# Order of the group loads, row-maximum writes and half stores in the sync engine's layer-0 attention step

A Trainium2 kernel in raw Bass, reviewed for correctness before it was run.

## The reference

~~~python
import numpy as np
import jax
import jax.numpy as jnp
def _softmax(x, axis=-1):
    return jax.nn.softmax(x, axis=axis)
def _gelu(x):
    return jax.nn.gelu(x, approximate=True)
def _silu(x):
    return jax.nn.silu(x)
def _sigmoid(x):
    return jax.nn.sigmoid(x)
def _layernorm(x, axis=-1, eps=1e-05):
    m = jnp.mean(x, axis=axis, keepdims=True)
    v = jnp.var(x, axis=axis, keepdims=True)
    return (x - m) / jnp.sqrt(v + eps)
def _scatter_add(tgt, idx, src, axis=0):
    return tgt.at[idx].add(src)
def _segment_sum(src, seg, n):
    return jax.ops.segment_sum(src, seg, n)
kernel_name = 'mk_recurrent_d2_jaxref_r8_b607f4'
def setup_inputs(seed: int=0):
    np.random.seed(seed)
    _w = jnp.asarray
    def _L0_attn_setup():
        import jax, jax.numpy as jnp
        import numpy as np
        B, N, D, H = (4, 256, 128, 16)
        HD = D // H
        key = jax.random.key(seed)
        k1, k2, k3 = jax.random.split(key, 3)
        scale = 1.0 / np.sqrt(D)
        return {'x': jax.random.normal(k1, (B, N, D), dtype=jnp.float32), 'w_qkv': jax.random.normal(k2, (D, 3 * D), dtype=jnp.float32) * scale, 'b_qkv': jnp.zeros((3 * D,), dtype=jnp.float32), 'w_proj': jax.random.normal(k3, (D, D), dtype=jnp.float32) * scale, 'b_proj': jnp.zeros((D,), dtype=jnp.float32)}
    _L0_attn_in = _L0_attn_setup()
    def _L0_ffn_setup():
        import jax, jax.numpy as jnp
        import numpy as np
        D = 128
        F = 352
        E = 8
        TOP_K = 2
        key = jax.random.key(seed)
        ks = jax.random.split(key, 6)
        std = 0.02
        x = jax.random.normal(ks[0], (2, 256, D), dtype=jnp.float32)
        router_w = jax.random.normal(ks[1], (D, E), dtype=jnp.float32) * std
        w1 = jax.random.normal(ks[2], (E, D, F), dtype=jnp.float32) * std
        v1 = jax.random.normal(ks[3], (E, D, F), dtype=jnp.float32) * std
        w2 = jax.random.normal(ks[4], (E, F, D), dtype=jnp.float32) * std
        bias = jnp.zeros((D,), dtype=jnp.float32)
        return {'x': x, 'router_w': router_w, 'w1': w1, 'v1': v1, 'w2': w2, 'bias': bias}
    _L0_ffn_in = _L0_ffn_setup()
    def _L1_attn_setup():
        import jax, jax.numpy as jnp
        import numpy as np
        B, L, D, H = (2, 256, 128, 16)
        d = D // H
        key = jax.random.key(seed)
        ks = jax.random.split(key, 6)
        X = jax.random.normal(ks[0], (B, L, D), dtype=jnp.float32)
        scale = 0.02
        Wq = scale * jax.random.normal(ks[1], (D, D), dtype=jnp.float32)
        Wk = scale * jax.random.normal(ks[2], (D, D), dtype=jnp.float32)
        Wv = scale * jax.random.normal(ks[3], (D, D), dtype=jnp.float32)
        Wc = scale * jax.random.normal(ks[4], (D, D), dtype=jnp.float32)
        Ltri = scale * jax.random.normal(ks[5], (H, d, d), dtype=jnp.float32)
        return {'X': X, 'Wq': Wq, 'Wk': Wk, 'Wv': Wv, 'Wc': Wc, 'Ltri': Ltri}
    _L1_attn_in = _L1_attn_setup()
    def _L1_ffn_setup():
        import jax, jax.numpy as jnp
        import numpy as np
        E, K = (8, 2)
        B, S, H, F = (2, 256, 128, 512)
        EPS = 1e-12
        def _expert_ffn(xf, Wi_e, bi_e, Wg_e, bg_e, Wo_e, bo_e, g_e, b_e):
            h = jax.nn.gelu(xf @ Wi_e + bi_e, approximate=False) * jax.nn.sigmoid(xf @ Wg_e + bg_e)
            r = xf + (h @ Wo_e + bo_e)
            mu = jnp.mean(r, axis=-1, keepdims=True)
            var = jnp.mean(jnp.square(r - mu), axis=-1, keepdims=True)
            return (r - mu) * jax.lax.rsqrt(var + EPS) * g_e + b_e
        key = jax.random.key(seed)
        ks = jax.random.split(key, 8)
        s = 0.02
        return {'x': jax.random.normal(ks[0], (B, S, H), jnp.float32), 'Wr': jax.random.normal(ks[1], (H, E), jnp.float32) * s, 'br': jnp.zeros((E,), jnp.float32), 'Wi': jax.random.normal(ks[2], (E, H, F), jnp.float32) * s, 'bi': jnp.zeros((E, F), jnp.float32), 'Wg': jax.random.normal(ks[3], (E, H, F), jnp.float32) * s, 'bg': jnp.zeros((E, F), jnp.float32), 'Wo': jax.random.normal(ks[4], (E, F, H), jnp.float32) * s, 'bo': jnp.zeros((E, H), jnp.float32), 'gamma': jnp.ones((E, H), jnp.float32), 'beta': jnp.zeros((E, H), jnp.float32)}
    _L1_ffn_in = _L1_ffn_setup()
    _d = {'L0_attn_x': _L0_attn_in['x'], 'L0_attn_w_qkv': _L0_attn_in['w_qkv'], 'L0_attn_b_qkv': _L0_attn_in['b_qkv'], 'L0_attn_w_proj': _L0_attn_in['w_proj'], 'L0_attn_b_proj': _L0_attn_in['b_proj'], 'L0_ffn_router_w': _L0_ffn_in['router_w'], 'L0_ffn_w1': _L0_ffn_in['w1'], 'L0_ffn_v1': _L0_ffn_in['v1'], 'L0_ffn_w2': _L0_ffn_in['w2'], 'L0_ffn_bias': _L0_ffn_in['bias'], 'L1_attn_Wq': _L1_attn_in['Wq'], 'L1_attn_Wk': _L1_attn_in['Wk'], 'L1_attn_Wv': _L1_attn_in['Wv'], 'L1_attn_Wc': _L1_attn_in['Wc'], 'L1_attn_Ltri': _L1_attn_in['Ltri'], 'L1_ffn_Wr': _L1_ffn_in['Wr'], 'L1_ffn_br': _L1_ffn_in['br'], 'L1_ffn_Wi': _L1_ffn_in['Wi'], 'L1_ffn_bi': _L1_ffn_in['bi'], 'L1_ffn_Wg': _L1_ffn_in['Wg'], 'L1_ffn_bg': _L1_ffn_in['bg'], 'L1_ffn_Wo': _L1_ffn_in['Wo'], 'L1_ffn_bo': _L1_ffn_in['bo'], 'L1_ffn_gamma': _L1_ffn_in['gamma'], 'L1_ffn_beta': _L1_ffn_in['beta']}
    _x0 = _d['L0_attn_x']
    _d['L0_attn_x'] = jax.random.normal(jax.random.fold_in(jax.random.key(seed), 1), (8, 512, 128), dtype=_x0.dtype)
    del _x0
    return _d
def reference(L0_attn_x, L0_attn_w_qkv, L0_attn_b_qkv, L0_attn_w_proj, L0_attn_b_proj, L0_ffn_router_w, L0_ffn_w1, L0_ffn_v1, L0_ffn_w2, L0_ffn_bias, L1_attn_Wq, L1_attn_Wk, L1_attn_Wv, L1_attn_Wc, L1_attn_Ltri, L1_ffn_Wr, L1_ffn_br, L1_ffn_Wi, L1_ffn_bi, L1_ffn_Wg, L1_ffn_bg, L1_ffn_Wo, L1_ffn_bo, L1_ffn_gamma, L1_ffn_beta):
    def _L0_attn_ref(x, w_qkv, b_qkv, w_proj, b_proj):
        import jax, jax.numpy as jnp
        import numpy as np
        B, N, D, H = (4, 256, 128, 16)
        HD = D // H
        b, n, c = x.shape
        h, hd = (H, HD)
        qkv = x @ w_qkv + b_qkv
        qkv = qkv.reshape(b, n, 3, h, hd)
        q = jnp.transpose(qkv[:, :, 0], (0, 2, 1, 3))
        k = jnp.transpose(qkv[:, :, 1], (0, 2, 1, 3))
        v = jnp.transpose(qkv[:, :, 2], (0, 2, 1, 3))
        attn = jnp.einsum('bhqd,bhkd->bhqk', q, k) * hd ** (-0.5)
        attn = jax.nn.softmax(attn, axis=-1)
        out = jnp.einsum('bhqk,bhkd->bhqd', attn, v)
        out = jnp.transpose(out, (0, 2, 1, 3)).reshape(b, n, c)
        return out @ w_proj + b_proj
    def _L0_ffn_ref(x, router_w, w1, v1, w2, bias):
        import jax, jax.numpy as jnp
        import numpy as np
        D = 128
        F = 352
        E = 8
        TOP_K = 2
        B, S, d = x.shape
        xt = x.reshape(B * S, d)
        scores = jax.nn.softmax(xt @ router_w, axis=-1)
        expert_weights, expert_idx = jax.lax.top_k(scores, TOP_K)
        h = jax.nn.gelu(jnp.einsum('td,edf->tef', xt, w1), approximate=False) * jnp.einsum('td,edf->tef', xt, v1)
        y = jnp.einsum('tef,efd->ted', h, w2)
        yk = jnp.take_along_axis(y, expert_idx[:, :, None], axis=1)
        out = jnp.sum(expert_weights[:, :, None] * yk, axis=1) + bias
        return out.reshape(B, S, d)
    def _L1_attn_ref(X, Wq, Wk, Wv, Wc, Ltri):
        import jax, jax.numpy as jnp
        import numpy as np
        B, L, D, H = (2, 256, 128, 16)
        d = D // H
        Bsz, Lq, Dm = X.shape
        Q = (X @ Wq.T).reshape(Bsz, Lq, H, d)
        K = (X @ Wk.T).reshape(Bsz, Lq, H, d)
        V = (X @ Wv.T).reshape(Bsz, Lq, H, d)
        KV = jnp.einsum('blhd,blhe->blhde', K, V)
        KVc = jnp.cumsum(KV, axis=1)
        Y = jnp.einsum('blhd,blhde->blhe', Q, KVc)
        mask = jnp.tril(jnp.ones((1, d, d), dtype=X.dtype))
        Lm = Ltri * mask
        Bm = Lm @ jnp.swapaxes(Lm, -2, -1)
        Y = jnp.einsum('hed,blhd->blhe', Bm, Y)
        Y = Y.reshape(Bsz, Lq, Dm)
        return Y @ Wc.T
    def _L1_ffn_ref(x, Wr, br, Wi, bi, Wg, bg, Wo, bo, gamma, beta):
        import jax, jax.numpy as jnp
        import numpy as np
        E, K = (8, 2)
        B, S, H, F = (2, 256, 128, 512)
        EPS = 1e-12
        def _expert_ffn(xf, Wi_e, bi_e, Wg_e, bg_e, Wo_e, bo_e, g_e, b_e):
            h = jax.nn.gelu(xf @ Wi_e + bi_e, approximate=False) * jax.nn.sigmoid(xf @ Wg_e + bg_e)
            r = xf + (h @ Wo_e + bo_e)
            mu = jnp.mean(r, axis=-1, keepdims=True)
            var = jnp.mean(jnp.square(r - mu), axis=-1, keepdims=True)
            return (r - mu) * jax.lax.rsqrt(var + EPS) * g_e + b_e
        b, s, h = x.shape
        T = b * s
        xf = x.reshape(T, h)
        probs = jax.nn.softmax(xf @ Wr + br, axis=-1)
        topw, topi = jax.lax.top_k(probs, K)
        topw = topw / jnp.sum(topw, axis=-1, keepdims=True)
        c = jnp.zeros((T, E), x.dtype).at[jnp.arange(T)[:, None], topi].set(topw)
        y = jax.vmap(_expert_ffn, in_axes=(None, 0, 0, 0, 0, 0, 0, 0, 0))(xf, Wi, bi, Wg, bg, Wo, bo, gamma, beta)
        out = jnp.einsum('te,eth->th', c, y)
        return out.reshape(b, s, h)
    x = L0_attn_x
    xn = _layernorm(x, axis=-1)
    s = _L0_attn_ref(xn, L0_attn_w_qkv, L0_attn_b_qkv, L0_attn_w_proj, L0_attn_b_proj)
    g = _silu(_L0_ffn_ref(xn, L0_ffn_router_w, L0_ffn_w1, L0_ffn_v1, L0_ffn_w2, L0_ffn_bias))
    x = x + s * g
    xn = _layernorm(x, axis=-1)
    s = _L1_attn_ref(xn, L1_attn_Wq, L1_attn_Wk, L1_attn_Wv, L1_attn_Wc, L1_attn_Ltri)
    g = _silu(_L1_ffn_ref(xn, L1_ffn_Wr, L1_ffn_br, L1_ffn_Wi, L1_ffn_bi, L1_ffn_Wg, L1_ffn_bg, L1_ffn_Wo, L1_ffn_bo, L1_ffn_gamma, L1_ffn_beta))
    x = x + s * g
    return x
_drawn_inputs = setup_inputs
def setup_inputs(seed=0):
    import zlib
    import numpy as np
    out = dict(_drawn_inputs(seed))
    spreads = {'L0_attn_b_qkv': (0.0, 0.8),
     'L0_attn_b_proj': (0.0, 0.8),
     'L0_ffn_bias': (0.0, 0.8),
     'L1_ffn_br': (0.0, 0.8),
     'L1_ffn_bi': (0.0, 0.8),
     'L1_ffn_bg': (0.0, 0.8),
     'L1_ffn_bo': (0.0, 0.8),
     'L1_ffn_gamma': (1.0, 0.6),
     'L1_ffn_beta': (0.0, 0.8)}
    factors = {'L0_attn_w_qkv': 8.0,
     'L0_attn_w_proj': 7.379,
     'L0_ffn_router_w': 8.0,
     'L0_ffn_w1': 8.0,
     'L0_ffn_v1': 8.0,
     'L0_ffn_w2': 8.0,
     'L1_attn_Wq': 8.0,
     'L1_attn_Wk': 8.0,
     'L1_attn_Wv': 8.0,
     'L1_attn_Wc': 8.0,
     'L1_attn_Ltri': 8.0,
     'L1_ffn_Wr': 8.0,
     'L1_ffn_Wi': 8.0,
     'L1_ffn_Wg': 8.0,
     'L1_ffn_Wo': 8.0}
    for name, (base, spread) in spreads.items():
        noise = np.random.default_rng([zlib.crc32(name.encode()), seed]).standard_normal(out[name].shape)
        drawn = base * np.exp(spread * noise) if base else spread * noise
        out[name] = jnp.asarray(drawn.astype(out[name].dtype))
    for name, factor in factors.items():
        out[name] = (out[name] * factor).astype(out[name].dtype)
    return out
~~~

## The kernel before

This version passed the check below.

Parts that the change does not touch are left out, as marked.

~~~python
from contextlib import ExitStack
import concourse.bass as bass
from concourse import mybir
F32 = mybir.dt.float32
F32R = mybir.dt.float32r
BF16 = mybir.dt.bfloat16
I32 = mybir.dt.int32
U32 = mybir.dt.uint32
ALU = mybir.AluOpType
ACT = mybir.ActivationFunctionType
AX = mybir.AxisListType.X
P = 128
EXPERTS = 8
SEQS = 8
SEQ = 512
QT = SEQ // P
TOK_TILES = SEQS * QT
HEADS = 16
HD = 8
GROUPS = 4
TILE = 512
TILES = 23
CHOICES = 2 * TOK_TILES
EPS_LN = 1e-5
EPS_EXPERT = 1e-12
def build(nc, x, w_qkv, b_qkv, w_proj, b_proj, router_w, w1, v1, w2, ffn_bias,
          Wq, Wk, Wv, Wc, Ltri, Wr, br, Wi, bi, Wg, bg, Wo, bo, gamma, beta, out):
    D = x.shape[2]
    F0 = w1.shape[2]
    F1 = Wi.shape[2]
    SCALE = float(HD) ** -0.5
    CH = [[(0, 128), (128, 128), (256, F0 - 256)], [(c * 128, 128) for c in range(F1 // 128)]]
    DX = D + 2
    slots_x = [nc.dram_tensor(f"slots_x{L}", [TILES * TILE, DX], F32, kind="Internal").ap() for L in range(2)]
    TOKENS, TOKEN_ROW = SEQS * SEQ, TILES * TILE
    token_y = nc.dram_tensor("token_y", [TOKEN_ROW + 2 * TOKENS, D], F32, kind="Internal").ap()
    halves_w = [nc.dram_tensor(f"halves_w{L}", [EXPERTS, P, 2, 2 * (F0, F1)[L]], F32, kind="Internal").ap()
                for L in range(2)]
    q_halves = nc.dram_tensor("q_halves", [SEQS, HEADS, 32, SEQ], F32, kind="Internal").ap()
    k_halves = nc.dram_tensor("k_halves", [SEQS, HEADS, 32, SEQ], F32, kind="Internal").ap()
    ctx = ExitStack()
    with ctx:
        def sb(name, shape, dt=F32):
            return ctx.enter_context(nc.sbuf_tensor(name, shape, dt))
        def sem(name):
            return ctx.enter_context(nc.semaphore(name))
        ps = ctx.enter_context(nc.psum_tensor("ps", [P, 8, 512], F32))
# ... lines 48 to 130 left out
        def stage():
            space = ExitStack()
            count = [0]
            def take(*shape, dt=F32):
                count[0] += 1
                return space.enter_context(nc.sbuf_tensor(f"stage{len(stages)}_{count[0]}", [P, *shape], dt)
# ... lines 137 to 141 left out
        NZ = TILES * TILE // P
        SLOT_PARTS = [(a, min(a + 12, NZ)) for a in range(0, NZ, 12)]
        N_SLOT = 16 * len(SLOT_PARTS)
        LOADS_AT, LOADS = 12 * SEQ, 8 * F1 + 14 * D + 8 * DX
# ... lines 146 to 158 left out
        vaug = take(2, QT, HEADS, 32)
        Ks = take_r(GROUPS, SEQ)
        Qs = take_r(GROUPS, SEQ)
        stages[-1].close()
        take, take_r = stage()
# ... lines 164 to 193 left out
        zg = take(2, QT, D)
        sg = take(2, QT, D)
        stages[-1].close()
        ld_x = [sem(f"ld_x{n}") for n in range(3)]
        ld_a = sem("ld_a")
        ld_b = sem("ld_b")
        zero_set = sem("zero_set")
        slots_zero = sem("slots_zero")
        pool_con = sem("pool_con")
        dve_chain = sem("dve_chain")
        pe_setup = sem("pe_setup")
        setup_ev = sem("setup_ev")
        two = lambda name: [sem(f"{name}{L}") for L in range(2)]
        veps_set, rstd_set, xn_set = two("veps_set"), two("rstd_set"), two("xn_set")
        tp_done, xhi_set, xlo_set = two("tp_done"), two("xhi_set"), two("xlo_set")
        logit_mm, z_set, e_set = two("logit_mm"), two("z_set"), two("e_set")
        hot_set, tot_mm, carry_set = two("hot_set"), two("tot_mm"), two("carry_set")
        pos_mm, pos_set, scattered = two("pos_mm"), two("pos_set"), two("scattered")
        row_set, ids_set, ids_now_set = sem("row_set"), two("ids_set"), two("ids_now_set")
        up_in = [[sem(f"up_in{L}{r}") for r in range(2)] for L in range(2)]
        xg_in = [[sem(f"xg_in{L}{r}") for r in range(2)] for L in range(2)]
        dn_in = [[sem(f"dn_in{L}{r}") for r in range(2)] for L in range(2)]
        vec_in = [sem(f"vec_in{r}") for r in range(2)]
        raw_in = [sem(f"raw_in{r}") for r in range(2)]
        raw_set = sem("raw_set")
        halves_stored = [sem(f"halves_stored{r}") for r in range(2)]
        gT_mm, ghi_set, glo_set = two("gT_mm"), two("ghi_set"), two("glo_set")
        gate_mm, up_mm, act_set = two("gate_mm"), two("up_mm"), two("act_set")
        h_set, down_mm, y_read = two("h_set"), two("down_mm"), two("y_read")
        xb_set, y_set = sem("xb_set"), (None, sem("y_set1"))
        est_chain, evar_set, erstd_set, xhat_set = (
            sem("est_chain"), sem("evar_set"), sem("erstd_set"), sem("xhat_set"))
        rows_go = sem("rows_go")
        shift_set = sem("shift_set")
        y_stored = [[sem(f"y_stored{L}{r}") for r in range(2)] for L in range(2)]
        gathered = [sem(f"gathered{n}") for n in range(4)]
        z_ready, silu_set, x_set = two("z_ready"), two("silu_set"), two("x_set")
        rows_weighted, gated_set = sem("rows_weighted"), sem("gated_set")
        stored = sem("stored")
        proj_mm, hi_set, lo_set, halves_out = (
            sem("proj_mm"), sem("hi_set"), sem("lo_set"), sem("halves_out"))
        group_in = [sem(f"group_in{r}") for r in range(2)]
        s_mm, max_set, nmT_mm, mhi_set, mlo_set, m_in = (
            sem("s_mm"), sem("max_set"), sem("nmT_mm"), sem("mhi_set"), sem("mlo_set"), sem("m_in"))
        ks_const = sem("ks_const")
        st_mm, exp_set, pv_mm, o_read, oT_mm, onorm_set = (
            sem("st_mm"), sem("exp_set"), sem("pv_mm"), sem("o_read"), sem("oT_mm"), sem("onorm_set"))
        rden_set = sem("rden_set")
        vT_mm, vT_set, vtp_mm, vaug_set = sem("vT_mm"), sem("vT_set"), sem("vtp_mm"), sem("vaug_set")
        vaug_const = sem("vaug_const")
        onT_mm, onT_set, out_mm, attn_set = sem("onT_mm"), sem("onT_set"), sem("out_mm"), sem("attn_set")
        xs_in = [sem(f"xs_in{n}") for n in range(4)]
        kv_even_set, kv_odd_set = sem("kv_even_set"), sem("kv_odd_set")
        qkv_mm, qkv_set, qT_mm, qT_set, state_mm, state_set = (
            sem("qkv_mm"), sem("qkv_set"), sem("qT_mm"), sem("qT_set"), sem("state_mm"), sem("state_set"))
        sum_mm, weigh_set, y1_set, y1T_mm, y1T_set, out1_mm, attn1_set = (
            sem("sum_mm"), sem("weigh_set"), sem("y1_set"), sem("y1T_mm"), sem("y1T_set"),
            sem("out1_mm"), sem("attn1_set"))
        def spread(ap, axis, shape):
            return ap.unsqueeze(axis).to_broadcast(shape)
        def seq_of(tile, b):
            return tile[:, b, :] if isinstance(b, int) else tile[:, bass.ds(b, 1), :].rearrange("p a n -> p (a n)")
        def rows_of(tile, b):
            return tile[:, b * QT:(b + 1) * QT, :] if isinstance(b, int) else tile[:, bass.ds(b * QT, QT), :]
        def split3(pe, out_ap, w_hi_ap, w_lo_ap, x_hi_ap, x_lo_ap, start=True, stop=True):
            pe.matmul(out_ap, w_hi_ap, x_hi_ap, start=start, stop=False)
            pe.matmul(out_ap, w_hi_ap, x_lo_ap, start=False, stop=False)
            return pe.matmul(out_ap, w_lo_ap, x_hi_ap, start=False, stop=stop)
        def steps(eng, step):
            class Now:
                def __init__(self, u):
                    self.main, self.tail = 0 <= u < 32, 1 <= u <= 32
                    self.max, self.load, self.low = 0 <= u + 2 < 32, 0 <= u + 3 < 32, 0 <= u + 1 < 32
                    self.next = u % GROUPS == 2 and -2 <= u < 24
                    self.halves = u % GROUPS == 3 and -1 <= u < 25
                    self.first = u < 1
                    self.even, self.tail_even, self.load_even = (n // GROUPS % 2 for n in (u, u - 1, u + 1))
            for u in range(-3, 1):
                step(u, u % GROUPS, u // GROUPS, Now(u))
            with eng.Fori(0, SEQS // 2 - 1) as b:
                for s in range(1, 9):
                    step(b * 8 + s, s % GROUPS, b * 2 + s // GROUPS, Now(s + 8))
            for u in range(25, 33):
                step(u, u % GROUPS, u // GROUPS, Now(u))
        def chunk_head(step, first=-4, end=0):
            for m in range(first, end):
                step(m, m, 0, lambda n, m=m: 0 <= m + n < TOK_TILES)
        def chunk_steps(eng, step):
            for m in range(0, 4):
                step(m, m, 0, lambda n, m=m: 0 <= m + n < TOK_TILES)
            with eng.Fori(0, TOK_TILES // 8 - 1) as k:
                for s in range(4, 12):
                    step(k * 8 + s, s, k, lambda n: True)
            for m in range(28, TOK_TILES + 3):
                step(m, m, 0, lambda n, m=m: 0 <= m + n < TOK_TILES)
        def load_output(eng, b, n):
            at = TOKEN_ROW + n * TOKENS + b * SEQ
            eng.dma_start(yg[:, b % 4, n, :, :], token_y[at:at + SEQ, :].rearrange("(t p) d -> p t d", p=P)
                          ).then_inc(gathered[b % 4], 16)
        def turned_bank(L, b):
            return b % 2 if L else (0, 1, 3, 4)[b % 4]
        def outer_product(eng, s):
            four = [P, HEADS, HD, HD]
            by_head = qkv[:, s % 4, :, :].rearrange("p n (h r) -> p n h r", r=HD)
            return eng.tensor_tensor(kv[:, s % 4, :, :, :], spread(by_head[:, 1, :, :], 2, four),
                                     spread(by_head[:, 2, :, :], 3, four), ALU.mult)
        def states_until(s, k):
            return k * 6 + 6 * (s // 8) + min(s % 8 + 1, 6)
        def chunk_of(s, k):
            return k * 2 + (s // 8 * 2 + s % 2), s % 8 // 2
        def bank_of(i):
            return 1 if i == 15 else i % 3
        def head_rows(tile, g, j):
            return tile[32 * j:32 * j + 32, g, :]
        def max_head(j):
            return (j + 2) % 4
        def read_before(i):
            return {0: -3, 1: 0, 2: -1, 15: 14}.get(i, i - 2)
        N_A, N_B = 4, 12
        X_PARTS = ((0, 2), (2, 4), (4, SEQS))
        PIECE = [(L, w, side, e) for L, pair in enumerate(((w1, v1), (Wi, Wg)))
                 for e in range(EXPERTS) for side, w in enumerate(pair)]
        PIECES = len(PIECE) // 2
        NDN = [2, 2]
        block = ctx.enter_context(nc.Block())
        @block.sync
        def _(sp):
            for n, (b0, b1) in enumerate(X_PARTS):
                sp.dma_start(xres[:, QT * b0:QT * b1, :],
                             x[b0:b1, :, :].rearrange("s (t p) d -> p (s t) d", p=P)).then_inc(ld_x[n], 16)
            sp.dma_start(wqkv[:, :], w_qkv).then_inc(ld_a, 16)
            sp.dma_start(bqkv_row[:, :], b_qkv.rearrange("(a n) -> a n", a=1)).then_inc(ld_a, 16)
            sp.dma_start(wrout[:, 0, :], router_w).then_inc(ld_a, 16)
            sp.dma_start(wrout[:, 1, :], Wr).then_inc(ld_a, 16)
            sp.wait_ge(vaug_const, 1)
            sp.dma_start(q_halves[:, :, 24:32, :].rearrange("b h r c -> (b h) (r c)"),
                         vaug.rearrange("p a t h r -> p (a t h r)")).then_inc(ld_b, 16)
            sp.dma_start(wproj[:, :], w_proj).then_inc(ld_b, 16)
            sp.dma_start(bproj_bc[:, :], b_proj.partition_broadcast(P)).then_inc(ld_b, 16)
            sp.dma_start(fbias_bc[:, :], ffn_bias.partition_broadcast(P)).then_inc(ld_b, 16)
            sp.dma_start(br_bc[:, :], br.partition_broadcast(P)).then_inc(ld_b, 16)
            for n, w in enumerate((Wq, Wk, Wv, Wc)):
                sp.dma_start(w4[:, n, :], w).then_inc(ld_b, 16)
            sp.dma_start(ltri[:, :], Ltri.rearrange("h e f -> (h e) f")).then_inc(ld_b, 16)
            nb = 4 * EXPERTS
            sp.dma_start(ebias_rows[0:nb, :], bi.rearrange("e (c p) -> (e c) p", p=P)).then_inc(ld_b, 16)
            sp.dma_start(ebias_rows[nb:2 * nb, :], bg.rearrange("e (c p) -> (e c) p", p=P)).then_inc(ld_b, 16)
            def max_rows(u, r, g):
                sp.wait_ge(mhi_set, u + 1)
                sp.wait_ge(mlo_set, u + 1)
                for row, src in ((24, m_hi), (25, m_lo)):
                    dst = Qs[row:P:32, g, :].bitcast(F32)
                    sp.dma_start(dst, src[:, r, :].bitcast(F32)).then_inc(m_in, 16)
            def store_halves(b):
                for o, dst in enumerate((k_halves, q_halves)):
                    sp.wait_ge(lo_set, b * 2 + (o + 1))
                    for n, half_rows in enumerate(((Hi, Lo, Hi), (Hi, Hi, Lo))[o]):
                        rows = (dst[b, :, 8 * n:8 * n + 8, :] if isinstance(b, int) else
                                dst[bass.ds(b, 1), :, 8 * n:8 * n + 8, :].rearrange("a h r n -> (a h) r n"))
                        sp.dma_start(rows, half_rows[:, 1 - o, :].bitcast(F32)).then_inc(halves_out, 16)
            def load_group(u, g, bw):
                if not (isinstance(u, int) and u < 1):
                    sp.wait_ge(st_mm, u * 16)
                sp.wait_ge(halves_out, bw * 96 + 96)
                g3 = (g + 3) % GROUPS
                def rows_of_heads(src, h0, h1, n):
                    rows = src[bw, h0:h1, 0:n, :] if isinstance(bw, int) else \
                        src[bass.ds(bw, 1), h0:h1, 0:n, :].rearrange("a h r n -> (a h) r n")
                    return rows.rearrange("h r n -> (h r) n")
                for j in range(4):
                    sp.dma_start(Ks[32 * j:32 * j + 24, g3, :].bitcast(F32),
                                 rows_of_heads(k_halves, 4 * g3 + j, 4 * g3 + j + 1, 24)).then_inc(group_in[g3 % 2], 16)
                sp.dma_start(Qs[:, g3, :].bitcast(F32),
                             rows_of_heads(q_halves, 4 * g3, 4 * g3 + 4, 32)).then_inc(group_in[g3 % 2], 16)
            def attend(u, g, b, now):
                if now.halves:
                    store_halves(b + 2)
                if now.low:
                    max_rows(u + 1, (g + 1) % 2, (g + 1) % GROUPS)
                if now.load:
                    load_group(u, g, b if g == 0 else b + 1)
            store_halves(0)
            sp.wait_ge(ld_b, 16 * N_B)
            sp.wait_ge(ks_const, GROUPS)
            steps(sp, attend)
            def expert_loads(L, first=False):
                nch = len(CH[L])
                F = (F0, F1)[L]
                down = (w2, Wo)[L]
                def expert_of(i):
                    return sp.value_load(eid[0:1, bass.ds(i, 1)], min_val=0, max_val=EXPERTS - 1)
                def load_up(i, r, e=None):
                    e = expert_of(i) if e is None else e
                    sp.dma_start(wu[:, r, :, 0:2 * F].bitcast(F32),
                                 halves_w[L][bass.ds(e, 1), :, :, :].rearrange("a p h n -> (a p) h n")
                                 ).then_inc(up_in[L][r], 16)
                def load_x(i, r, e=None):
                    sp.dma_start(xg[:, r, :, :].rearrange("p k d -> p (k d)"),
                                 slots_x[L][bass.ds(i * TILE, TILE), :].rearrange("(p k) d -> p (k d)", p=P)
                                 ).then_inc(xg_in[L][r], 16)
                    if L == 1 and e is not None:
                        load_bo(r, e)
                def load_bo(r, e):
                    sp.dma_start(bo_row[:, r, :], bo[bass.ds(e, 1), :].to_broadcast([P, D])).then_inc(xg_in[1][r], 16)
                def load_down(i, r, e=None):
                    e = expert_of(i) if e is None else e
                    wd = down[bass.ds(e, 1), :, :].rearrange("a f n -> (a f) n")
                    if L == 0:
                        sp.dma_start(wdn[:, r, 0:2, :],
                                     wd[0:2 * P, :].rearrange("(c p) n -> p c n", p=P)).then_inc(dn_in[L][r], 16)
                        sp.dma_start(wdn[0:F - 2 * P, r, 2, :], wd[2 * P:F, :]).then_inc(dn_in[L][r], 16)
                    else:
                        sp.dma_start(wdn[:, r, :, :],
                                     wd.rearrange("(c p) n -> p c n", p=P)).then_inc(dn_in[L][r], 16)
                        sp.dma_start(ebcol[:, r, :],
                                     ebias[:, bass.ds(e, 1), :].rearrange("p a n -> p (a n)")).then_inc(dn_in[L][r], 16)
                def load_vecs(i, r, e=None):
                    e = expert_of(i) if e is None else e
                    for n, w in enumerate((gamma, beta)):
                        sp.dma_start(vecs[:, r, n, :],
                                     w[bass.ds(e, 1), :].to_broadcast([P, D])).then_inc(vec_in[r], 16)
                def first_weights():
                    sp.wait_ge(pos_set[L], 2)
                    sp.wait_ge(halves_out, SEQS * 96)
                    for r in range(2):
                        sp.wait_ge(halves_stored[r], 16 * PIECES)
                    for i in range(2):
                        e = expert_of(i)
                        load_up(i, i, e)
                        load_down(i, i, e)
                        if L == 1:
                            load_bo(i, e)
                            load_vecs(i, i, e)
                if first:
                    first_weights()
                    return
                sp.wait_ge(scattered[L], 16 * CHOICES)
                for i in range(2):
                    load_x(i, i)
                def refill(i, r, down=True):
                    e1 = expert_of(i + 1) if down else None
                    e2 = expert_of(i + 2)
                    if down:
                        sp.wait_ge(down_mm[L], i * nch)
                        load_down(i + 1, 1 - r, e1)
                    sp.wait_ge(gT_mm[L], i + 1)
                    sp.wait_ge(ids_set[L], i + 1)
                    if L == 1:
                        sp.wait_ge(xb_set, i + 1)
                    load_x(i + 2, r, e2)
                    sp.wait_ge(up_mm[L], (i + 1) * nch)
                    load_up(i + 2, r, e2)
                    if L == 1 and down:
                        sp.wait_ge(y_set[1], i)
                        load_vecs(i + 1, 1 - r, e1)
                refill(0, 0, down=False)
                refill(1, 1)
                with sp.Fori(1, TILES // 2 - 1) as k:
                    refill(k * 2, 0)
                    refill(k * 2 + 1, 1)
                refill(TILES - 3, 0)
                sp.wait_ge(down_mm[L], (TILES - 2) * nch)
                load_down(TILES - 1, 0)
                if L == 1:
                    sp.wait_ge(y_set[1], TILES - 2)
                    load_vecs(TILES - 1, 0)
            def load_outputs(L):
                for r in range(2):
                    sp.wait_ge(y_stored[L][r], 64 * ((TILES + 1 - r) // 2))
                for b in range(SEQS):
                    if b >= 4:
                        sp.wait_ge(z_ready[L], b - 3)
                    load_output(sp, b, 0)
            def store_out(b):
                sp.wait_ge(x_set[1], b + 1)
                sp.dma_start(out[b, :, :].rearrange("(t p) d -> p t d", p=P),
                             xres[:, QT * b:QT * (b + 1), :]).then_inc(stored, 16)
            expert_loads(0, first=True)
            expert_loads(0)
            load_outputs(0)
            def load_chunk(m, s, k, now):
                if now(4):
                    if now(0):
                        sp.wait_ge(qkv_mm, m + 1)
                    b, c = chunk_of(s + 4, k)
                    for n, src in enumerate((xT_hi, xT_lo)):
                        sp.dma_start(xs[:, s % 4, n, :].bitcast(F32),
                                     seq_of(src, b)[:, c * P:(c + 1) * P].bitcast(F32)).then_inc(xs_in[s % 4], 16)
            sp.wait_ge(xlo_set[1], 2)
            chunk_head(load_chunk)
            sp.wait_ge(xlo_set[1], SEQS)
            chunk_steps(sp, load_chunk)
            expert_loads(1, first=True)
            expert_loads(1)
            load_outputs(1)
            for b in range(SEQS):
                store_out(b)
            sp.wait_ge(stored, 16 * SEQS)
        @block.gpsimd
        def _(pool):
            def fill(ap, value):
                pool.memset(ap, value).then_inc(pool_con, 1)
            fill(ident[:, :], 0.0)
            fill(before[:, :], 1.0)
            fill(ones_b[:, :], 1.0)
            fill(before64[:, :], 1.0)
            fill(ones64[:, :], 1.0)
            fill(causal[:, :], 1.0)
            fill(before8[:, :, :], 1.0)
            fill(half[:, :], -0.5)
            fill(one_row[:, :], 1.0)
            fill(kmask[:, :], 1.0)
            pool.wait_ge(pool_con, 10)
            def keep(ap, pattern, base, mult, op=ALU.is_ge, fill_with=0.0):
                pool.affine_select(out=ap, in_=ap, compare_op=op, fill=fill_with, base=base,
                                   pattern=pattern, channel_multiplier=mult).then_inc(pool_con, 1)
            keep(ident[:, :], [[-1, P]], 0, 1, ALU.not_equal, 1.0)
            keep(before[:, :], [[1, P]], -1, -1)
            keep(before64[:, :], [[1, CHOICES]], -1, -1)
            keep(causal[:, :], [[1, P]], 0, -1)
            keep(before8[:, :, :], [[1, EXPERTS], [-1, EXPERTS]], -1, 0)
            pool.iota(key8[:, :], [[-1, EXPERTS]], base=EXPERTS, channel_multiplier=0,
                      allow_small_or_imprecise_dtypes=True).then_inc(pool_con, 1)
            pool.iota(thr[:, :], [[TILE, EXPERTS]], base=0, channel_multiplier=0,
                      allow_small_or_imprecise_dtypes=True).then_inc(pool_con, 1)
            pool.iota(tile_no[:, :], [[1, TILES]], base=0, channel_multiplier=0,
                      allow_small_or_imprecise_dtypes=True).then_inc(pool_con, 1)
            keep(kmask[:, :], [[-32, 4]], -24, 1)
            pool.wait_ge(pool_con, 19)
            keep(kmask[:, :], [[32, 4]], 25, -1)
            def clear(n):
                a, b = SLOT_PARTS[n]
                pool.memset(zeros[:, a:b, :], 0.0).then_inc(zero_set, 1)
            clear(0)
            def empty_slots():
                pool.wait_ge(halves_out, 96)
                pool.wait_ge(zero_set, len(SLOT_PARTS))
                pool.iota(zeros[:, :, D:D + 1], [[1, NZ], [0, 1]], base=0, channel_multiplier=NZ,
                          allow_small_or_imprecise_dtypes=True).then_inc(zero_set, 1)
                pool.wait_ge(zero_set, len(SLOT_PARTS) + 1)
                for a, b in SLOT_PARTS:
                    pool.dma_start(slots_x[0].rearrange("(p a) d -> p a d", p=P)[:, a:b, :],
                                   zeros[:, a:b, :]).then_inc(slots_zero, 16)
            def copy_slots():
                for n, (a, b) in enumerate(SLOT_PARTS):
                    pool.wait_ge(slots_zero, N_SLOT + 16 * n)
                    pool.dma_start(slots_x[1].rearrange("(p a) d -> p (a d)", p=P)[:, a * DX:b * DX],
                                   slots_x[0].rearrange("(p a) d -> p (a d)", p=P)[:, a * DX:b * DX]
                                   ).then_inc(slots_zero, 16)
            links = [26]
            def link(ins):
                ins.then_inc(pool_con, 1)
                links[0] += 1
                pool.wait_ge(pool_con, links[0])
            def routing():
                W3 = [P, CHOICES, EXPERTS]
# ... lines 550 to 575 left out
            def load_piece(n):
                L, w, side, e = PIECE[n]
                F = (F0, F1)[L]
# ... lines 579 to 598 left out
            def outer(m):
                pool.wait_ge(qkv_set, m + 1)
                if m >= 4:
                    pool.wait_ge(sum_mm, m - 3)
                outer_product(pool, m).then_inc(kv_odd_set if m % 2 else kv_even_set, 1)
            def token_root(L, b):
                t = slice(b * QT, (b + 1) * QT)
# ... lines 606 to 611 left out
            def norm_and_scatter(L):
                if L == 0:
                    pool.wait_ge(slots_zero, 2 * N_SLOT)
                else:
                    pool.wait_ge(xn_set[1], SEQS)
                    for m in (0, 1, 2):
# ... lines 618 to 640 left out
            def experts(L):
# ... lines 642 to 651 left out
                def rows_of_tile(i, r):
                    pool.wait_ge(ids_set[L], i + 1)
                    if not (isinstance(i, int) and i < 2):
                        pool.wait_ge(y_stored[L][r], (i - r) * 32)
                    pool.tensor_copy(ids_now[:, r, :], ids[:, i, :] if isinstance(i, int) else
                                     ids[:, bass.ds(i, 1), :].rearrange("p a q -> p (a q)")).then_inc(ids_now_set[L], 1)
                def scatter(i, r, part=range(4)):
                    if 0 in part:
                        pool.wait_ge(ids_now_set[L], i + 1)
                    if L == 0:
                        pool.wait_ge(y_read[0], i + 1)
                    else:
                        pool.wait_ge(rows_weighted, i * 4 + (part[-1] + 1))
                    pool.sem_inc(rows_go, 1)
# ... lines 666 to 723 left out
        def _(pe):
# ... lines 725 to 797 left out
            def attend(u, g, b, now):
                v, g2 = u + 2, (g + 2) % GROUPS
                for t in range(4):
                    if isinstance(u, int) and u == 0 and t == 0:
# ... lines 802 to 808 left out
                    for j in range(4):
# ... lines 810 to 823 left out
                        if j == 2 and t == 0 and now.tail:
                            output(u - 1, (g + 3) % GROUPS, 3, now.tail_even)
                        if j == 2 and t >= 1 and now.main:
                            if t == 1:
# ... lines 828 to 830 left out
                            output(u, g, t - 1, now.even)
                    if t == 0 and now.low:
                        pe.wait_ge(max_set, (u + 2) * 16)
                        if now.halves:
# ... lines 835 to 847 left out
                    if t == 1 and now.tail:
                        if now.low:
                            pe.wait_ge(mhi_set, u + 2)
                            pe.wait_ge(mlo_set, u + 2)
                        else:
                            pe.wait_ge(onorm_set, u - 1)
                        pe.wait_ge(o_read, u)
# ... lines 855 to 862 left out
                    if t == 2:
# ... lines 864 to 867 left out
                        if g == 0 and now.tail:
# ... lines 869 to 871 left out
                            mm.then_inc(onT_mm, 1)
                        if g == 3 and now.load:
                            if now.tail:
                                pe.wait_ge(onorm_set, u)
                            elif now.low:
                                pe.wait_ge(mhi_set, u + 2)
                                pe.wait_ge(mlo_set, u + 2)
                            split3(pe, ps[:, 6, :], wq_hi[:, 2, :], wq_lo[:, 2, :], seq_of(xT_hi, b + 1),
                                   seq_of(xT_lo, b + 1)).then_inc(vT_mm, 1)
                    if t == 3:
# ... lines 882 to 884 left out
                        if g == 0 and now.tail:
# ... lines 886 to 889 left out
                            mm.then_inc(out_mm, 1)
                        if g == 3 and now.load:
                            pe.wait_ge(vT_set, b + 2)
                            for q in range(QT):
# ... lines 894 to 907 left out
            def experts(L):
                F = (F0, F1)[L]
# ... lines 910 to 932 left out
                def down(i, r, f, k, fresh=False):
                    n, par = i * nch + f, (r * nch + f) % 2
                    M = CH[L][f][1]
# ... lines 936 to 962 left out
            def chunk(m, s, k, now):
# ... lines 964 to 979 left out
                if now(0):
                    if s % 2 == 0:
                        pe.wait_ge(kv_even_set, k * 4 + (s // 2 + 1))
                    else:
                        pe.wait_ge(kv_odd_set, k * 4 + (s // 2 + 1))
                    if now(-2):
# ... lines 986 to 1029 left out
        def _(act):
# ... lines 1031 to 1042 left out
            def attend(u, g, b, now):
                for t in range(4):
                    for j in range(4):
# ... lines 1046 to 1060 left out
                        if (t, j) == (0, 3) and now.tail:
                            act.wait_ge(pv_mm, u * 4)
                            act.activation(o_sb, ps[:, 5, :], copy_f).then_inc(o_read, 1)
                        if (t, j) == (0, 3) and now.low:
                            act.wait_ge(nmT_mm, u + 2)
                            if not (isinstance(u, int) and u + 1 < 2):
                                act.wait_ge(m_in, u * 32)
                            act.activation(m_hi[:, (g + 1) % 2, :], ps[0:16, 6, 0:P], copy_f).then_inc(mhi_set, 1)
                        if (t, j) == (2, 3) and now.next:
                            high_half(b + 2, 0, 6)
                        if (t, j) == (2, 3) and g == 3 and now.load:
                            act.wait_ge(vT_mm, b + 2)
                            act.activation(vT, ps[:, 6, :], ident_f, bias=cols[:, 2:3]).then_inc(vT_set, 1)
# ... lines 1074 to 1076 left out
                        if (t, j) == (3, 3) and now.next:
                            high_half(b + 2, 1, 6)
                        if (t, j) == (3, 3) and g == 3 and now.load:
                            act.wait_ge(vtp_mm, b + 2)
                            act.activation(vaug[:, now.load_even, :, :, 0:HD],
                                           ps[:, 6, :].rearrange("p (t h r) -> p t h r", t=QT, r=HD),
                                           copy_f).then_inc(vaug_set, 1)
            def experts(L):
# ... lines 1085 to 1088 left out
                def tile(i, r, k, first=False, last=False):
                    for f in range(nch):
# ... lines 1091 to 1096 left out
                        if L == 0:
                            act.activation(gact[0:M, par, :], ps[0:M, 1 + 2 * par, :], ACT.Gelu).then_inc(act_set[L], 1)
                        else:
                            act.activation(gact[:, par, :], ps[:, 1 + 2 * par, :], ACT.Gelu,
                                           bias=ebcol[:, r, f:f + 1])
# ... lines 1102 to 1124 left out
            def chunk(m, s, k, now):
                if now(-3):
                    b, c = chunk_of(s - 3, k)
                    t = b * QT + c
                    act.wait_ge(out1_mm, m - 2)
                    act.activation(attn[:, t, :] if isinstance(t, int) else
                                   attn[:, bass.ds(t, 1), :].rearrange("p a d -> p (a d)"),
                                   ps[:, 5, P:2 * P], copy_f).then_inc(attn1_set, 1)
# ... lines 1133 to 1169 left out
            for b in range(SEQS + 1):
                if b < SEQS:
                    normed(0, b)
                if b == 0:
                    act.wait_ge(setup_ev, 1)
                if b < GROUPS:
                    act.activation(Ks[:, b, :], krows[:, :].to_broadcast([P, SEQ]), copy_f).then_inc(ks_const, 1)
                if b == 4:
# ... lines 1178 to 1207 left out
        def _(dve):
# ... lines 1209 to 1348 left out
            def attend(u, g, b, now):
                gt, v = (g + 3) % GROUPS, u + 2
                for t in range(4):
                    for j in range(4):
# ... lines 1353 to 1360 left out
                        if isinstance(u, int) and u == -1 and (t, j) == (2, 1):
                            dve.wait_ge(e_set[0], 2)
                            first_tiles()
                            tile_experts().then_inc(hot_set[0], 1)
                        if (t, j) == (1, 0) and now.low:
                            dve.wait_ge(mhi_set, u + 2)
                            dve.wait_ge(nmT_mm, u + 2)
# ... lines 1368 to 1388 left out
            def experts(L):
                nch = len(CH[L])
                def low_rows(i, r):
# ... lines 1392 to 1395 left out
                    dve.tensor_copy(wrow[:, r, :], xg[:, r, :, D + 1])
                    dve.tensor_copy(ids[:, i, :] if isinstance(i, int) else
                                    ids[:, bass.ds(i, 1), :].rearrange("p a q -> p (a q)"),
                                    xg[:, r, :, D]).then_inc(ids_set[L], 1)
# ... lines 1400 to 1455 left out
                def tile(i, r, k, first=False, last=False):
                    for f in range(nch):
# ... lines 1458 to 1461 left out
                        if L == 0:
                            dve.wait_ge(up_mm[L], n + 1)
                            dve.tensor_tensor(hT[0:M, par, :], ps[0:M, 2 + 2 * par, :], gact[0:M, par, :],
                                              ALU.mult).then_inc(h_set[L], 1)
                        else:
                            dve.scalar_tensor_tensor(hT[:, par, :], gsig[:, par, :], 1.0, gact[:, par, :],
                                                     ALU.add, ALU.mult).then_inc(h_set[L], 1)
# ... lines 1469 to 1586 left out
_INS = ['L0_attn_x', 'L0_attn_w_qkv', 'L0_attn_b_qkv', 'L0_attn_w_proj', 'L0_attn_b_proj', 'L0_ffn_router_w',
# ... lines 1588 to 1590 left out
def kernel(**inputs):
# ... lines 1592 to 1596 left out
    for name in _INS:
        a = np.ascontiguousarray(inputs[name])
        arrays[f"in_{name}"] = a
        args.append(nc.dram_tensor(f"in_{name}", a.shape, mybir.dt.from_np(a.dtype), kind="ExternalInput").ap())
    shape = inputs['L0_attn_x'].shape
    args.append(nc.dram_tensor("out_x", shape, F32, kind="ExternalOutput").ap())
# ... lines 1603 to 1606 left out
~~~

## The change

In each attention step the sync engine now issues the Ks/Qs prefetch for the group three units ahead first, then writes the row-maximum rows for the next unit, then stores the projected halves of a later sequence. The prefetch no longer sits behind the waits on `mhi_set`, `mlo_set` and `lo_set`, so its transfers can start as soon as the slot is free. The set of transfers, their semaphores and their own waits stay the same.

~~~diff
--- before.py
+++ after.py
@@ -365,14 +365,14 @@
                                  rows_of_heads(k_halves, 4 * g3 + j, 4 * g3 + j + 1, 24)).then_inc(group_in[g3 % 2], 16)
                 sp.dma_start(Qs[:, g3, :].bitcast(F32),
                              rows_of_heads(q_halves, 4 * g3, 4 * g3 + 4, 32)).then_inc(group_in[g3 % 2], 16)
             def attend(u, g, b, now):
+                if now.load:
+                    load_group(u, g, b if g == 0 else b + 1)
+                if now.low:
+                    max_rows(u + 1, (g + 1) % 2, (g + 1) % GROUPS)
                 if now.halves:
                     store_halves(b + 2)
-                if now.low:
-                    max_rows(u + 1, (g + 1) % 2, (g + 1) % GROUPS)
-                if now.load:
-                    load_group(u, g, b if g == 0 else b + 1)
             store_halves(0)
             sp.wait_ge(ld_b, 16 * N_B)
             sp.wait_ge(ks_const, GROUPS)
             steps(sp, attend)
~~~

## The check

The check is the build for the chip, then a run in the instruction-level simulator with its race detector on. The run must end, and the outputs must be finite and agree with the reference within bounds. The ways it can end:

A. it passes
B. a data race: two accesses to the same memory (SBUF, PSUM or DRAM) that nothing orders, a PSUM bank conflict among them
C. a semaphore race: a wait that different increments can meet, or an increment or clear that is not ordered with a wait and can change what the wait sees
D. deadlock or hang: instructions wait on each other for ever, whether the build finds the cycle, the simulator stops, or the run times out
E. NaN or inf turns up in an output or on the way
F. wrong values: finite, but they differ from the reference by more than the check allows
G. a read of memory that was never written or still holds another tile's data, or an access out of bounds
H. the build refuses the kernel: no space, an operand or instruction that the hardware rules do not allow, or a check of the builder such as low-precision accumulation
I. the chip stops the program with an error

## The review, before the run

The change only permutes three calls on the SP queue. What matters is which waits used to stand in front of each transfer and no longer do.

**Qs/Ks slot reuse.** `load_group(u)` fills slot (u+3)%4, last used by unit u-1. `sp.wait_ge(st_mm, u * 16)` covers that use. `max_rows(u + 1)` writes slot (u+1)%4, a different slot. For one unit the full Qs load still precedes its maximum rows, because `mhi_set` depends on the scores of that unit. Safe.

**halves_out.** There are six transfers, so 96 per sequence. Sequence bw is first loaded at u%4==1. `store_halves(bw)` is issued at u%4==3 two steps earlier, now last in that step. At u=3 the load waits for 192 before the stores of sequence 2 are issued. At u=5 it waits for 288 with only sequences 0 to 2 issued. Counts and order hold.

**Deadlock.** `load_group(u)` needs PE to finish unit u-1. That needs `max_rows(u-1)`, issued at SP step u-2. `max_rows(u+1)` needs `nmT_mm` from PE step u, which comes after those `st_mm` increments anyway. `store_halves` waits only on `lo_set`, and nothing visible makes `mhi_set` depend on that store. No cycle found.

**m_in.** PE makes the next unit's transposed maxima in step u, after it has begun that step's score work, and `max_rows` keeps its waits on `mhi_set` and `mlo_set`. Unchanged by the reorder.

**group_in.** This is the doubtful place. Each `load_group` issues five transfers, 80 counts, on `group_in[g3 % 2]`. Units w and w+2 therefore share a semaphore, while loads run three units ahead. Unit w+2 may be issued only after unit w's full count has arrived, for instance because PE has passed its wait for unit w.

- Steady state, u>=1: `st_mm >= u*16` means PE finished step u-1. PE works on the scores of unit v = u+2, so step u-1 included the `group_in` wait for unit u+1. The load of unit u+3 is ordered after it.
- u=0: the load of unit 3 shares with unit 1. It follows `max_rows(0)` of the previous SP step. `mhi_set >= 1` needs `nmT_mm` from PE step -1, issued after the t=0 scores of unit 1. Ordered, if the hidden wait stands at the head of the unit.
- u=-1: the load of unit 2 goes on `group_in[0]`, shared with unit 0. `if not (isinstance(u, int) and u < 1):` skips the `st_mm` wait. `halves_out >= 96` was already met at u=-3.

Before the change, `max_rows(0)` stood ahead of that last load. Its `mhi_set >= 1` proved that unit 0's scores, and so its `group_in[0]` wait, were over. That wait is now behind the load.

SP therefore issues units 0, 1 and 2 back to back. Ten transfers, 160 counts, can be in flight on `group_in[0]` while PE waits for unit 0's 80. Any five of the ten meet that wait. The Trainium skill's page "DMA: Bandwidth & Descriptors" says that completion is not FIFO per issuing engine and asks for one semaphore per in-flight slot. Nothing else in `steps` orders the two loads.

In simulated time the older transfers probably land first, so values may well be right. The order is still unproven, and the race detector is on. The rest of the kernel separates such streams carefully (`ld_x` has three semaphores, `xs_in` four), which suggests the rule is enforced.

Shapes, dtypes, operand rules, PSUM and numerics are untouched. The `Ks` constants are still waited for with `ks_const` before the first step.

Least trust: `load_group(u, ...)` at u=-1, ahead of `max_rows(u + 1, ...)`.

Chances: A 10%, B 6%, C 79%, D 2%, E 0.5%, F 1%, G 1%, H 0.3%, I 0.2%.

Forecast: C

## The result

The version failed with a semaphore race.

~~~text
SemaphoreRace: PE (I-2781) waits for semaphore $212 group_in0 >= 80, which can be met by SP (I-83) (incremented it to 16), SP (I-84) (incremented it to 32), SP (I-85) (incremented it to 48), SP (I-86) (incremented it to 64), SP (I-87) (incremented it to 80) and also by SP (I-95) (incremented it to 96), SP (I-96) (incremented it to 112), SP (I-97) (incremented it to 128), SP (I-98) (incremented it to 144), SP (I-99) (incremented it to 160): on hardware the wait may pass after either.
~~~

## The repair

A later version passed the same check. Against the failing version:

~~~diff
--- before.py
+++ after.py
@@ -348,18 +348,20 @@
                 for o, dst in enumerate((k_halves, q_halves)):
                     sp.wait_ge(lo_set, b * 2 + (o + 1))
                     for n, half_rows in enumerate(((Hi, Lo, Hi), (Hi, Hi, Lo))[o]):
                         rows = (dst[b, :, 8 * n:8 * n + 8, :] if isinstance(b, int) else
                                 dst[bass.ds(b, 1), :, 8 * n:8 * n + 8, :].rearrange("a h r n -> (a h) r n"))
                         sp.dma_start(rows, half_rows[:, 1 - o, :].bitcast(F32)).then_inc(halves_out, 16)
             def load_group(u, g, bw):
                 if not (isinstance(u, int) and u < 1):
                     sp.wait_ge(st_mm, u * 16)
+                elif u >= -1:
+                    sp.wait_ge(s_mm, u * 16 + 17)
                 sp.wait_ge(halves_out, bw * 96 + 96)
                 g3 = (g + 3) % GROUPS
                 def rows_of_heads(src, h0, h1, n):
                     rows = src[bw, h0:h1, 0:n, :] if isinstance(bw, int) else \
                         src[bass.ds(bw, 1), h0:h1, 0:n, :].rearrange("a h r n -> (a h) r n")
                     return rows.rearrange("h r n -> (h r) n")
                 for j in range(4):
                     sp.dma_start(Ks[32 * j:32 * j + 24, g3, :].bitcast(F32),
                                  rows_of_heads(k_halves, 4 * g3 + j, 4 * g3 + j + 1, 24)).then_inc(group_in[g3 % 2], 16)
~~~

## Why

**The lines.** Each `load_group` issues five transfers, each with `.then_inc(group_in[g3 % 2], 16)`, so one unit adds 80 to a semaphore that units two apart share. SP loads three units ahead: step u=-3 loads unit 0, u=-2 loads unit 1 and u=-1 loads unit 2. Units 0 and 2 have g3 = 0 and 2, so both count on `group_in[0]`.

Before u=1, `if not (isinstance(u, int) and u < 1):` skips the `st_mm` wait. The only wait left inside `load_group` is `halves_out`. For these three loads bw is 0, so it asks for 96, which u=-3 has already met.

**What used to order them.** `now.low` and `now.halves` are both first true at u=-1. In the passing version that step ran `store_halves(1)`, then `max_rows(0, ...)`, then `load_group(-1, ...)`. `max_rows(0, ...)` waits for `mhi_set >= 1`. ACT sets that after `act.wait_ge(nmT_mm, u + 2)`, which is 1 at u=-1. On PE, the t == 0 branch of step -1 first waits for `max_set >= 16`, the row maxima of unit 0. Those need unit 0's scores, which PE can only compute after its `group_in` wait for unit 0. So the unit-2 transfers were issued after that wait had passed.

**What the change did.** `load_group` now runs first in the step. At u=-1 SP reaches it with no wait tied to PE's progress on unit 0's scores, because u=-3 and u=-2 have neither `low` nor `halves`. SP can issue the loads of units 0, 1 and 2 in a row.

**The message.** It says PE waits for `group_in0 >= 80`. I-83 to I-87 raise the semaphore from 0 to 80: five transfers, unit 0. I-95 to I-99 raise it from 80 to 160: five more, unit 2.

Seven instruction numbers lie between the two groups. If each wait takes one number, that is one `halves_out` wait plus five transfers for unit 1, and one `halves_out` wait for unit 2. It leaves no room for `max_rows` or `store_halves`, which agrees with the reading above. The threshold 80 is unit 0's, so the second group should not be able to reach this wait.

**The repair.** `elif u >= -1: sp.wait_ge(s_mm, u * 16 + 17)` asks for `s_mm >= 1` at u=-1. The name and the step of 16 per unit say that this is the first finished score of unit 0. A finished score lies behind PE's `group_in` wait for unit 0, so the unit-2 transfers are ordered after it again. That is a cure: it restores the missing order directly and leaves the new call order alone. The later version passed.

At u=0 the same line asks for `s_mm >= 17`, the first score of unit 1, before unit 3 is loaded on `group_in[1]`. That load already follows `max_rows(0, ...)` of the previous SP step. The message names only `group_in0`.

**Not settled.** PE's `group_in` wait and the `s_mm` and `nmT_mm` increments are in lines left out, so their places are inferred from the repair and the passing runs. Whether the u=0 wait was needed is not shown; a repair with only the u=-1 wait is not run. Whether the failing version would have given right values is not shown either.

## On a chip

It could do harm: PE might start unit 0's scores on rows of `Ks` or `Qs` that have not landed, with counts from unit 2's transfers filling the 80. This rests on the Trainium skill's "DMA: Bandwidth & Descriptors", which reports stale data read on trn2 when two DMAs in flight shared a semaphore; how likely it is in this kernel is not shown.

## The review in hindsight

The forecast and the cause were right. The deciding step was to treat the u=-1 prologue apart from the steady state. It found that the `st_mm` wait is skipped there, that `halves_out >= 96` is already met, and that `mhi_set` in `max_rows(0)` had held the unit-2 load back. "Ten transfers, 160 counts" is what the message shows, and the semaphore named is the predicted one.

One phrase is loose: "Any five of the ten meet that wait." Each transfer's 16 may arrive piecemeal from several DMA engines, so on the chip any 80 counts meet the wait, without five whole transfers being complete. This does not alter the conclusion.

The u=0 load was called ordered only on a condition about a line left out. The repair guards that load as well, and no run shows whether it had to.

## What to carry to other kernels

When calls on one queue are reordered, list for each transfer the waits that used to stand ahead of it, including waits inside other helpers; one of them may have been the only order between two uses of a semaphore. Check the prologue trips separately, because guards such as `u < 1` can drop the wait that protects the steady state. Where loads that share a semaphore run ahead and each is waited for at its own count, check that the later load cannot be issued before the earlier one's full count has arrived, for instance because the consumer's wait for it has provably passed.
